# A change to a kernel

A Trainium2 kernel in raw Bass. Each change is traced through the code before it is run; then its result is given, and at the end why.

## The inputs

From the reference program:

~~~python
kernel_name = 'mk_adj_resnorm_d2_adj_r2_f76ee5'
~~~

The reference program's inputs, by name, type and shape:

~~~text
x: float32 [16, 512, 128]
adj: float32 [16, 512, 512]
nodemask: float32 [16, 512]
L0_gnn_weight: float32 [5, 128, 128]
L0_gnn_w_ih: float32 [384, 128]
L0_gnn_w_hh: float32 [384, 128]
L0_gnn_b_ih: float32 [384]
L0_gnn_b_hh: float32 [384]
L1_gnn_W1: float32 [5, 128, 256]
L1_gnn_b1: float32 [5, 256]
L1_gnn_W2: float32 [5, 256, 128]
L1_gnn_b2: float32 [5, 128]
L1_gnn_fusion_w: float32 [5]
~~~

## The kernel

This version passes the check below. Parts that the changes do not touch are left out, as marked.

~~~python
from contextlib import ExitStack
import concourse.bass as bass
from concourse import mybir
ALU = mybir.AluOpType
ACT = mybir.ActivationFunctionType
AX_X = mybir.AxisListType.X
F32 = mybir.dt.float32
F16 = mybir.dt.float16
U32 = mybir.dt.uint32
P = 128
B, N, D = 16, 512, 128
L = 5
NI = N // P
K = B * L
LAST = K - B
GROUPS = [list(range(25)), [0, 1, 2, 3, 4, 5, 6, 7, 8], [0, 9, 10, 11, 12, 13, 14],
          [6, 7, 8, 12, 13, 14], [3, 4, 5, 9, 10, 11]]
G = len(GROUPS)
HID = 256
NH = HID // P
Q = 4
S = P // Q
NC = B // Q
EPS = 1e-5
WSCALE = 1024.0
UNSCALE = 1.0 / WSCALE
MIDDLE = (14, 62)
SEGMENTS = [0, (1, 13), 13, MIDDLE, 62, 63, 64, 65, 66, 67, 68, (69, 77), 77, 78, 79]
TAIL = [80, 81, 82, 83, 84]
def walk(eng, iteration, before=None):
    for seg in SEGMENTS:
        if isinstance(seg, int):
            if before and seg in before:
                before[seg]()
            iteration(seg, seg)
        else:
            with eng.Fori(seg[0], seg[1] - 3, 4) as k0:
                for j in range(4):
                    iteration(k0 + j, seg[0] + j)
    for k in TAIL:
        iteration(k, k)
def graph_of(k):
    return k % B if isinstance(k, int) else (k & (B - 1))
def layer_of(k):
    return k // B if isinstance(k, int) else (k >> 4)
def half(k):
    return k // 2 if isinstance(k, int) else (k >> 1)
def quarter(k):
    return k // 4 if isinstance(k, int) else (k >> 2)
def runs_of(members):
    runs = []
    for m in members:
        if runs and runs[-1][-1] == m - 1:
            runs[-1].append(m)
        else:
            runs.append([m])
    return runs
def one(i):
    return slice(i, i + 1) if isinstance(i, int) else bass.ds(i, 1)
def graph_net_kernel(nc, x, adj, nodemask, weight, w_ih, w_hh, b_ih, b_hh, W1, b1, W2, b2, fusion_w, out):
    ctx = ExitStack()
    with ctx:
        def sb(name, shape, dt):
            return ctx.enter_context(nc.sbuf_tensor(name, shape, dt))
        def pb(name, shape):
            return ctx.enter_context(nc.psum_tensor(name, shape, F32))
        def sem(name):
            return ctx.enter_context(nc.semaphore(name))
        A16 = sb("A16", [P, B, NI, N], F16)
        HT = sb("HT", [P, B, 2, N], F16)
        H = sb("H", [P, B, N], F32)
        AS = sb("AS", [P, 2, NI, N], F32)
        XS = sb("XS", [P, 4, NI, D], F32)
        NAT = sb("NAT", [P, 2, 2, NI, D], F16)
        AG = sb("AG", [P, 2, 2, N], F16)
        HF = sb("HF", [P, 2, N], F32)
        Y = sb("Y", [P, 4, NI, D], F32)
        R = sb("R", [P, N], F32)
        Z = sb("Z", [P, N], F32)
        T = sb("T", [P, N], F32)
        NN = sb("NN", [P, N], F32)
        E = sb("E", [P, N], F32)
        WC = sb("WC", [P, L, 2, 3, D], F16)
        WH = sb("WH", [P, 2, 3, D], F16)
        BRZ = sb("BRZ", [P, 2], F32)
        BHN = sb("BHN", [P, 1], F32)
        IDF = sb("IDF", [P, P], F32)
        ID16 = sb("ID16", [P, P], F16)
        I32 = sb("I32", [P, S], F32)
        rows_m, rows_i, rows_h, rows_1 = 0, B * NI, B * NI + 3, B * NI + 6
        ROWS = sb("ROWS", [rows_1 + G * NH, P], F32)
        COLS = sb("COLS", [P, rows_1 + G * NH], F32)
        MASK = COLS[:, 0:rows_i].rearrange("p (b i) -> p b i", b=B)
        BI = COLS[:, rows_i:rows_h]
        BH = COLS[:, rows_h:rows_1]
        B1 = COLS[:, rows_1:].rearrange("p (g j) -> p g j", g=G)
        ST = sb("ST", [P, NI, 6], F32)
        MV = sb("MV", [P, 4, NI, 2], F32)
        VE = sb("VE", [P, 4, NI + 1], F32)
        RS = sb("RS", [P, 4, NI + 1], F32)
        NB = sb("NB", [P, 4, NI], F32)
        NHALF = sb("NHALF", [P, G * NC], F32)
        BD = sb("BD", [P, G, NC, Q, S], F32)
        X1 = sb("X1", [P, NC, D], F32)
        CM = sb("CM", [P, G, S], F32)
        CMT = sb("CMT", [P, G, S], F32)
        FW = sb("FW", [P, G], F32)
        FS = sb("FS", [P, 4], F32)
        MS = sb("MS", [P, G], F32)
        DEG = sb("DEG", [P, 3, G * NC], F32)
        DG = [DEG[:, i, :] for i in range(3)]
        scr = A16[:, B - 4:B, :, :].rearrange("p b i n -> p (b i n)").bitcast(F32)
        off = [0]
        def scratch(n):
            off[0] += n
            assert off[0] <= 4 * NI * N // 2
            return scr[:, off[0] - n:off[0]]
        WL = scratch(L * D).rearrange("p (l e) -> p l e", l=L)
        WLT = scratch(L * D).rearrange("p (l e) -> p l e", l=L)
        WI = scratch(3 * D).rearrange("p (g e) -> p g e", g=3)
        WHS = scratch(3 * D).rearrange("p (g e) -> p g e", g=3)
        WIT = scratch(3 * D)
        y_flat = Y[:, :, :, :].rearrange("p s i d -> p (s i d)")
        y_end = G * NC * S
        AM = y_flat[:, 0:y_end].rearrange("p (g c m) -> p g c m", g=G, c=NC)
        AT = y_flat[:, y_end:2 * y_end].rearrange("p (g c m) -> p g c m", g=G, c=NC)
        AB = y_flat[:, 2 * y_end:2 * y_end + NC * S].rearrange("p (c m) -> p c m", c=NC)
        AMF = y_flat[:, 0:y_end].rearrange("p (x m) -> p x m", m=S)
# ... lines 129 to 133 left out
        YM = as_flat[:, w_end:w_end + NI * D].rearrange("p (i d) -> p i d", i=NI)
        lateA = A16[:, :, :, :].rearrange("p b i n -> p (b i n)").bitcast(F32)
        YT = lateA[:, 0:G * N].rearrange("p (g n) -> p g n", g=G)
        H1 = lateA[:, G * N:3 * G * N].rearrange("p (g j n) -> p g j n", g=G, j=NH)
        S2 = lateA[:, 3 * G * N:4 * G * N].rearrange("p (g c e) -> p g c e", g=G, c=NC)
        U = lateA[:, 4 * G * N:(4 * G + 2) * N].rearrange("p (s c e) -> p s c e", s=2, c=NC)
        FU = lateA[:, (4 * G + 2) * N:(4 * G + 3) * N].rearrange("p (c e) -> p c e", c=NC)
        ZO = lateA[:, (4 * G + 3) * N:(4 * G + 4) * N].rearrange("p (c e) -> p c e", c=NC)
        pAG = pb("pAG", [P, N])
        pR = pb("pR", [P, N])
        pZ = pb("pZ", [P, N])
        pIN = pb("pIN", [P, N])
        pHN = pb("pHN", [P, N])
        pF = pb("pF", [P, N])
        pT = pb("pT", [P, 2, N])
        ld_x = [sem(f"ld_x{i}") for i in range(4)]
        ld_a = [sem(f"ld_a{i}") for i in range(2)]
        ld_w = sem("ld_w")
        ld_c = sem("ld_c")
        ld_f = sem("ld_f")
        ld_g = sem("ld_g")
        st_y = [sem(f"st_y{i}") for i in range(4)]
# ... lines 156 to 158 left out
        prep_t = sem("prep_t")
        prep_v = sem("prep_v")
        prep_a = sem("prep_a")
        wsplit_l = sem("wsplit_l")
        fw_max = sem("fw_max")
        chain = sem("chain")
        deg_v = sem("deg_v")
        BD_STEPS = 4 + Q
# ... lines 167 to 178 left out
        in_mm = sem("in_mm")
        z_mm = sem("z_mm")
        sig_r = sem("sig_r")
        sig_z = sem("sig_z")
        t_v = sem("t_v")
        u_v = sem("u_v")
        n_a = sem("n_a")
# ... lines 186 to 188 left out
        h_hi = sem("h_hi")
        h_lo = sem("h_lo")
        f_mm = sem("f_mm")
        f_ym = sem("f_ym")
        f_y = sem("f_y")
        f_st = sem("f_st")
# ... lines 195 to 214 left out
        def _(sp):
            def load_x(slot, b):
                sp.dma_start(XS[:, slot, :, :],
                             x[one(b), :, :].rearrange("b (i p) d -> p (b i) d", p=P)).then_inc(ld_x[slot], 16)
            def load_a(slot, b):
                sp.dma_start(AS[:, slot, :, :],
                             adj[one(b), :, :].rearrange("b (i p) n -> p (b i) n", p=P)).then_inc(ld_a[slot], 16)
            load_x(0, 0)
            for row, src in ((rows_m, nodemask.rearrange("b (i p) -> (b i) p", p=P)),
                             (rows_i, b_ih.rearrange("(g p) -> g p", p=P)),
                             (rows_h, b_hh.rearrange("(g p) -> g p", p=P)),
                             (rows_1, b1.rearrange("g (j p) -> (g j) p", p=P))):
                sp.dma_start(ROWS[row:row + src.shape[0], :], src).then_inc(ld_w, 16)
            sp.dma_start(WI, w_ih.rearrange("(g c) d -> c g d", c=P)).then_inc(ld_w, 16)
            sp.dma_start(WHS, w_hh.rearrange("(g c) d -> c g d", c=P)).then_inc(ld_w, 16)
            sp.dma_start(WL, weight.rearrange("l d e -> d l e")).then_inc(ld_w, 16)
            load_a(0, 0)
            sp.dma_start(FW[:, :], fusion_w.partition_broadcast(P)).then_inc(ld_f, 16)
            load_x(1, 1)
            load_x(2, 2)
            load_x(3, 3)
            load_a(1, 1)
            with sp.Fori(2, 11, 4) as b0:
                for j in range(4):
                    sp.wait_ge(a_cast, b0 + j - 1)
                    load_a(j % 2, b0 + j)
                    sp.wait_ge(nat_lo, b0 + j - 1)
                    load_x(j, b0 + j + 2)
            for b in range(14, B):
                sp.wait_ge(a_cast, b - 1)
                load_a(b % 2, b)
            for b in range(4):
                sp.wait_ge(nat_lo, B - 3 + b)
                load_x(b, b)
            sp.wait_ge(a_cast, B)
            sp.dma_start(W1S, W1.rearrange("g d e -> d g e")).then_inc(ld_g, 16)
            sp.dma_start(W2S, W2.rearrange("g (j h) e -> h g j e", j=NH)).then_inc(ld_g, 16)
            sp.dma_start(B2S, b2.partition_broadcast(P)).then_inc(ld_g, 16)
            def store_y(b, slot):
                sp.wait_ge(f_on, b + 1)
                sp.dma_start(out[one(b), S:P, :].rearrange("b p d -> p (b d)"),
                             Y[S:P, slot, 0, :]).then_inc(st_y[slot], 16)
                sp.dma_start(out[one(b), P:N, :].rearrange("b (i p) d -> p (b i) d", p=P),
                             Y[:, slot, 1:NI, :]).then_inc(st_y[slot], 16)
            with sp.Fori(0, B - 7, 4) as f0:
                for j in range(4):
                    store_y(f0 + j, j)
                    sp.wait_ge(st_y[j], 32 * (quarter(f0 + j) + 1))
                    load_x(j, f0 + j + 4)
            for f in range(B - 4, B):
                store_y(f, f % 4)
            for q in range(Q):
                sp.wait_ge(z_o, 1)
                sp.dma_start(out.rearrange("(c q) n d -> q n c d", q=Q)[q, 0:S],
                             ZO[S * q:S * q + S, :, :]).then_inc(st_z, 16)
            for slot in range(4):
                sp.wait_ge(st_y[slot], 32 * (B // 4))
            sp.wait_ge(st_z, 16 * Q)
        @block.gpsimd
        def _(pool):
            nc.gpsimd.memset(IDF[:, :], 0.0).then_inc(ident, 1)
            pool.wait_ge(ident, 1)
            nc.gpsimd.affine_select(out=IDF[:, :], in_=IDF[:, :], compare_op=ALU.not_equal, fill=1.0,
                                    base=0, pattern=[[-1, P]], channel_multiplier=1).then_inc(ident, 1)
            pool.wait_ge(ident, 2)
            nc.gpsimd.tensor_copy(ID16[:, :], IDF[:, :]).then_inc(ident, 1)
            nc.gpsimd.memset(NHALF[:, :], -0.5)
            nc.gpsimd.memset(CM[:, :, :], 0.0).then_inc(masks0, 1)
            pool.wait_ge(masks0, 1)
            for g, members in enumerate(GROUPS):
                for run in runs_of(members):
                    last = nc.gpsimd.memset(CM[:, g, run[0]:run[-1] + 1], 1.0)
            last.then_inc(masks0, 1)
            for q in range(Q):
                pool.dma_start(AB[S * q:S * q + S, :, :],
                               adj.rearrange("(c q) n m -> q n c m", q=Q)[q, 0:S, :, 0:S]).then_inc(ld_c, 16)
            def natural_lo(k, s):
                pool.wait_ge(nat_hi, k + 1)
                nc.gpsimd.tensor_tensor(NAT[:, s % 2, 1, :, :], XS[:, s % 4, :, :], NAT[:, s % 2, 0, :, :],
                                        ALU.subtract).then_inc(nat_lo, 1)
            def iteration(k, s):
                if LAST <= s - 1 < K:
                    pool.wait_ge(n_a, k)
                    pool.wait_ge(h_v, k - 1)
                    nc.gpsimd.tensor_tensor(E[:, :], H[:, one(graph_of(k - 1)), :], NN[:, :],
                                            ALU.subtract).then_inc(d_v, 1)
                if s + 3 < B:
                    natural_lo(k + 3, s + 3)
                if s + 2 < B:
                    b = graph_of(k + 2)
                    pool.wait_ge(t_ev, k + 3)
                    nc.gpsimd.tensor_tensor(H[:, one(b), :], HT[:, one(b), 0, :], HT[:, one(b), 1, :],
                                            ALU.add).then_inc(hm, 1)
                if LAST <= s - 2 < K:
                    f, slot = k - 2 - LAST, (s - 2) % 4
                    pool.wait_ge(f_ym, f + 1)
                    pool.wait_ge(ld_x[slot], 16 * (B // 4) + 16 * (quarter(f) + 1))
                    nc.gpsimd.tensor_tensor(Y[:, slot, :, :], YM[:, :, :], XS[:, slot, :, :],
                                            ALU.add).then_inc(f_y, 1)
                if LAST <= s - 3 < K:
                    f, w = k - 3 - LAST, (s - 3) % 4
                    pool.wait_ge(f_var, f + 1)
                    nc.gpsimd.tensor_tensor(RS[:, w, :], VE[:, w, :], NHALF[:, 0:NI + 1], ALU.pow).then_inc(f_rs, 1)
            natural_lo(0, 0)
            natural_lo(1, 1)
            natural_lo(2, 2)
            for b in range(2):
                pool.wait_ge(t_ev, b + 1)
                nc.gpsimd.tensor_tensor(H[:, b, :], HT[:, b, 0, :], HT[:, b, 1, :], ALU.add).then_inc(hm, 1)
            def prepare_adjacency():
                g_ = nc.gpsimd
                n = [0]
                def link(ins):
                    n[0] += 1
                    ins.then_inc(bd_p, 1)
                    pool.wait_ge(bd_p, n[0])
                pool.wait_ge(ld_c, 16 * Q)
                for g in range(G):
                    last = g_.tensor_tensor(AM[:, g, :, :], AB[:, :, :],
# ... lines 334 to 336 left out
                g_.memset(BD[:, :, :, :, :].rearrange("p g c q s -> p (g c q s)"), 0.0).then_inc(am_p, 1)
                pool.wait_ge(deg_v, 1)
                link(g_.tensor_tensor(DG[1], DG[0], NHALF[:, :], ALU.pow))
                link(g_.tensor_tensor(DG[2], DG[2], DG[1], ALU.mult))
                g_.tensor_tensor(AMF, AMF, DG[2][:, :, None].to_broadcast([P, G * NC, S]), ALU.mult).then_inc(am_p, 1)
                pool.wait_ge(deg_v, 2)
                pool.wait_ge(am_p, 2)
                for q in range(Q):
                    rows = slice(S * q, S * q + S)
# ... lines 346 to 349 left out
            walk(pool, iteration, {62: prepare_adjacency})
            pool.wait_ge(z_v, 3)
            nc.gpsimd.tensor_tensor(RS[:, 0, 0:NC], VE[:, 0, 0:NC], NHALF[:, 0:NC], ALU.pow).then_inc(z_p, 1)
        @block.tensor
        def _(pe):
            mm = nc.tensor.matmul
            pe.wait_ge(ident, 2)
            pe.wait_ge(ld_w, 16 * 7)
            for g in range(3):
                nc.tensor.transpose(pR[:, g * D:(g + 1) * D], WI[:, g, :], IDF[:, :])
            last = None
            for g in range(3):
                last = nc.tensor.transpose(pZ[:, g * D:(g + 1) * D], WHS[:, g, :], IDF[:, :])
            last.then_inc(prep_t, 1)
            for l in range(4):
                nc.tensor.transpose(pIN[:, l * D:(l + 1) * D], WL[:, l, :], IDF[:, :])
            nc.tensor.transpose(pHN[:, 0:D], WL[:, 4, :], IDF[:, :]).then_inc(prep_t, 1)
            rows = ROWS.shape[0]
            nc.tensor.transpose(pF[:, 0:rows], ROWS[:, :], IDF[0:rows, 0:rows]).then_inc(prep_t, 1)
            def transpose_step(k, s):
                if s == 0:
                    pe.wait_ge(ident, 3)
                if s < B:
                    pe.wait_ge(nat_lo, k + 1)
                else:
                    pe.wait_ge(h_lo, k - B + 1)
                if s > 0:
                    pe.wait_ge(t_ev, k)
                b = graph_of(k)
                for h in range(2):
                    for i in range(NI):
                        src = (NAT[:, s % 2, h, i, :] if s < B
                               else HT[:, one(b), h, i * P:(i + 1) * P].rearrange("p b n -> p (b n)"))
                        last = mm(pT[:, h, i * P:(i + 1) * P], src, ID16[:, :], start=True, stop=True)
                last.then_inc(t_mm, 1)
            def aggregate(k, s):
                b = graph_of(k)
                if s < B - 1:
                    pe.wait_ge(nat_lo, k + 1)
                    pe.wait_ge(a_cast, k + 1)
                else:
                    if s == B - 1:
                        pe.wait_ge(nat_lo, B)
                        pe.wait_ge(a_cast, B)
                    pe.wait_ge(t_ev, k + 1)
                if s > 0:
                    pe.wait_ge(ag_lo, k)
                for h in range(2):
                    for i in range(NI):
                        last = mm(pAG[:, :], NAT[:, s % 2, h, i, :], A16[:, one(b), i, :],
                                  start=(h == 0 and i == 0), stop=(h == 1 and i == NI - 1))
                last.then_inc(ag_mm, 1)
            def split_product(bank, w_hi, w_lo, v_hi, v_lo, start, stop):
                mm(bank[:, :], w_hi, v_hi, start=start, stop=False)
                mm(bank[:, :], w_hi, v_lo, start=False, stop=False)
                return mm(bank[:, :], w_lo, v_hi, start=False, stop=stop)
            def gates(k, s, between):
                b = graph_of(k)
                l = layer_of(k) if MIDDLE[0] <= s < MIDDLE[1] else s // B
                ht = [HT[:, one(b), h, :] for h in range(2)]
                pe.wait_ge(t_ev, k + 1)
                if s > 0:
                    pe.wait_ge(t_v, k)
                split_product(pHN, WH[:, 0, 2, :], WH[:, 1, 2, :], ht[0], ht[1], True, True)
                if s > 0:
                    pe.wait_ge(sig_r, k)
                split_product(pR, WH[:, 0, 0, :], WH[:, 1, 0, :], ht[0], ht[1], True, False)
                if s > 0:
                    pe.wait_ge(sig_z, k)
                split_product(pZ, WH[:, 0, 1, :], WH[:, 1, 1, :], ht[0], ht[1], True, False)
                between()
                ag = [AG[:, s % 2, h, :] for h in range(2)]
                def wc(h, g):
                    if isinstance(l, int):
                        return WC[:, l, h, g, :]
                    return WC[:, one(l), h, g, :].rearrange("p l d -> p (l d)")
                pe.wait_ge(ag_lo, k + 1)
                split_product(pR, wc(0, 0), wc(1, 0), ag[0], ag[1], False, True).then_inc(r_mm, 1)
                if s > 0:
                    pe.wait_ge(u_v, k)
                split_product(pIN, wc(0, 2), wc(1, 2), ag[0], ag[1], True, True).then_inc(in_mm, 1)
                split_product(pZ, wc(0, 1), wc(1, 1), ag[0], ag[1], False, True).then_inc(z_mm, 1)
            def back(k, s):
                pe.wait_ge(h_v, k + 1)
                if s > LAST:
                    pe.wait_ge(f_ym, k - LAST)
                for i in range(NI):
                    last = nc.tensor.transpose(pF[:, i * P:(i + 1) * P], HF[:, s % 2, i * P:(i + 1) * P], IDF[:, :])
                last.then_inc(f_mm, 1)
            def iteration(k, s):
                if s + 1 < K:
                    aggregate(k + 1, s + 1)
                if s + 2 < K:
                    transpose_step(k + 2, s + 2)
                if s < K:
                    gates(k, s, lambda: back(k - 2, s - 2) if s - 2 >= LAST else None)
                elif s - 2 < K:
                    back(k - 2, s - 2)
            transpose_step(0, 0)
            transpose_step(1, 1)
            pe.wait_ge(prep_v, 2)
            for l in range(L):
                bank = (pR, pZ)[l % 2]
                if l >= 2:
                    pe.wait_ge(wsplit_l, l - 1)
                mm(bank[:, 0:3 * D], WLT[:, l, :], WIT, start=True, stop=True).then_inc(prep_t, 1)
            pe.wait_ge(wsplit_l, L)
            aggregate(0, 0)
            walk(pe, iteration)
            banks_a, banks_s, banks_d = (pAG, pF), (pHN, pIN), (pT[:, 0, :], pT[:, 1, :])
            def conv_a(g):
                if g >= 2:
                    pe.wait_ge(c_ae, g - 1)
                bank = banks_a[g % 2]
                for c in range(NC):
                    last = mm(bank[:, c * P:(c + 1) * P], X1[:, c, :],
                              BD[:, g, c, :, :].rearrange("p q n -> p (q n)"), start=True, stop=True)
                last.then_inc(c_a, 1)
            def conv_b(g):
                pe.wait_ge(c_ae, g + 1)
                for j, bank in enumerate((pR, pZ)):
                    if g >= 1:
                        pe.wait_ge(c_be, NH * (g - 1) + j + 1)
                    mm(bank[:, :], W1S[:, g, j * P:(j + 1) * P], YT[:, g, :], start=True, stop=True).then_inc(c_b, 1)
            def conv_s(g):
                pe.wait_ge(c_be, NH * (g + 1))
                if g >= 2:
                    pe.wait_ge(c_se, g - 1)
                bank = banks_s[g % 2]
                for c in range(NC):
                    for j in range(NH):
                        last = mm(bank[:, c * P:(c + 1) * P], H1[:, g, j, c * P:(c + 1) * P], W2S[:, g, j, :],
                                  start=(j == 0), stop=(j == NH - 1))
                last.then_inc(c_s, 1)
            def conv_d(g):
                pe.wait_ge(c_se, g + 1)
                if g >= 2:
                    pe.wait_ge(c_u, g - 1)
                bank = banks_d[g % 2]
                for c in range(NC):
                    last = mm(bank[:, c * P:(c + 1) * P], BD[:, g, c, :, :].rearrange("p q n -> p (q n)"),
                              S2[:, g, c, :], start=True, stop=True)
                last.then_inc(c_d, 1)
# ... lines 493 to 500 left out
        def _(act):
            def natural_hi(k, s):
                act.wait_ge(ld_x[s % 4], 16 * (quarter(k) + 1))
                if s >= 2:
                    act.wait_ge(ag_mm, k - 1)
                nc.scalar.activation(NAT[:, s % 2, 0, :, :], XS[:, s % 4, :, :], ACT.Copy).then_inc(nat_hi, 1)
            def evacuate_transpose(k, s):
                act.wait_ge(t_mm, k + 1)
                if s < B:
                    dst = HT[:, one(graph_of(k)), :, :].rearrange("p b h n -> p (b h) n")
                else:
                    act.wait_ge(ag_mm, k - 1)
                    dst = NAT[:, s % 2, :, :, :].rearrange("p h i d -> p h (i d)")
                nc.scalar.activation(dst, pT[:, :, :], ACT.Copy).then_inc(t_ev, 1)
            def aggregated_hi(k, s):
                act.wait_ge(ag_mm, k + 1)
                if s >= 2:
                    act.wait_ge(z_mm, k - 1)
                nc.scalar.activation(AG[:, s % 2, 0, :], pAG[:, :], ACT.Copy).then_inc(ag_hi, 1)
            def state_hi(k, s):
                act.wait_ge(h_v, k + 1)
                b = graph_of(k)
                nc.scalar.activation(HT[:, one(b), 0, :], H[:, one(b), :], ACT.Copy).then_inc(h_hi, 1)
            def normalise(k, s):
                act.wait_ge(f_nb, k - LAST + 1)
                w = s % 4
                for i in range(NI):
                    last = nc.scalar.activation(Y[:, s % 4, i, :], Y[:, s % 4, i, :], ACT.Identity,
                                                bias=NB[:, w, i:i + 1], scale=RS[:, w, i:i + 1])
                last.then_inc(f_on, 1)
            def iteration(k, s):
                if s + 1 < K:
                    aggregated_hi(k + 1, s + 1)
                if s + 2 < K:
                    evacuate_transpose(k + 2, s + 2)
                if s + 3 < B:
                    natural_hi(k + 3, s + 3)
                if LAST <= s - 5 < K:
                    normalise(k - 5, s - 5)
                if s < K:
                    act.wait_ge(r_mm, k + 1)
                    if s > 0:
                        act.wait_ge(t_v, k)
                    nc.scalar.activation(R[:, :], pR[:, :], ACT.Sigmoid, bias=BRZ[:, 0:1], scale=UNSCALE)\
                        .then_inc(sig_r, 1)
                    if 0 <= s - 1 < LAST:
                        state_hi(k - 1, s - 1)
                    act.wait_ge(z_mm, k + 1)
                    if s > 0:
                        act.wait_ge(e_v, k)
                    nc.scalar.activation(Z[:, :], pZ[:, :], ACT.Sigmoid, bias=BRZ[:, 1:2], scale=UNSCALE)\
                        .then_inc(sig_z, 1)
                    act.wait_ge(u_v, k + 1)
                    if s > 0:
                        act.wait_ge(h_v, k)
                    nc.scalar.activation(NN[:, :], T[:, :], ACT.Tanh, bias=BI[:, 2:3], scale=UNSCALE)\
                        .then_inc(n_a, 1)
            natural_hi(0, 0)
            natural_hi(1, 1)
            evacuate_transpose(0, 0)
            evacuate_transpose(1, 1)
            aggregated_hi(0, 0)
            natural_hi(2, 2)
            act.wait_ge(fw_max, 1)
            nc.scalar.activation(FW[:, :], FW[:, :], ACT.Exp, bias=FS[:, 0:1], scale=1.0).then_inc(prep_a, 1)
            act.wait_ge(wsplit_l, L)
            walk(act, iteration)
            for t in range(G + 4):
                if 0 <= t - 1 < G:
                    g = t - 1
                    for j, bank in enumerate((pR, pZ)):
                        act.wait_ge(c_b, NH * g + j + 1)
                        nc.scalar.activation(H1[:, g, j, :], bank[:, :], ACT.Relu, bias=B1[:, g, j:j + 1])\
                            .then_inc(c_be, 1)
                if 0 <= t - 2 < G:
                    g = t - 2
                    act.wait_ge(c_s, g + 1)
                    nc.scalar.activation(S2[:, g, :, :].rearrange("p c e -> p (c e)"), (pHN, pIN)[g % 2][:, :],
                                         ACT.Copy).then_inc(c_se, 1)
        @block.vector
        def _(dve):
            v = nc.vector
            links = [0]
            def link(ins):
                links[0] += 1
                ins.then_inc(chain, 1)
                dve.wait_ge(chain, links[0])
            def cast_adjacency(k, s):
                dve.wait_ge(ld_a[s % 2], 16 * (half(k) + 1))
                v.tensor_scalar(A16[:, one(graph_of(k)), :, :].rearrange("p b i n -> p (b i n)"),
                                AS[:, s % 2, :, :].rearrange("p i n -> p (i n)"), 0.0, None,
                                ALU.not_equal).then_inc(a_cast, 1)
            def aggregated_lo(k, s):
                dve.wait_ge(ag_hi, k + 1)
                v.tensor_tensor(AG[:, s % 2, 1, :], pAG[:, :], AG[:, s % 2, 0, :], ALU.subtract).then_inc(ag_lo, 1)
            dve.wait_ge(prep_t, 1)
            v.tensor_copy(WIT, pR[:, 0:3 * D])
            whh = pZ[:, 0:3 * D].rearrange("p (g d) -> p g d", g=3)
            link(v.tensor_scalar(WH[:, 0, :, :], whh, WSCALE, None, ALU.mult))
            v.scalar_tensor_tensor(out=WH[:, 1, :, :], in0=whh, scalar=WSCALE, in1=WH[:, 0, :, :],
                                   op0=ALU.mult, op1=ALU.subtract)
            dve.wait_ge(prep_t, 2)
            v.tensor_copy(WLT[:, 0:4, :].rearrange("p l d -> p (l d)"), pIN[:, :]).then_inc(prep_v, 1)
            v.tensor_copy(WLT[:, 4, :], pHN[:, 0:D]).then_inc(prep_v, 1)
            dve.wait_ge(prep_t, 3)
            link(v.tensor_copy(COLS[:, :], pF[:, 0:COLS.shape[1]]))
            v.tensor_tensor(BRZ[:, :], BI[:, 0:2], BH[:, 0:2], ALU.add)
            v.tensor_scalar(BHN[:, :], BH[:, 2:3], WSCALE, None, ALU.mult)
            cast_adjacency(0, 0)
            for l in range(L):
                dve.wait_ge(prep_t, 4 + l)
                src = (pR, pZ)[l % 2][:, 0:3 * D].rearrange("p (g d) -> p g d", g=3)
                link(v.tensor_scalar(WC[:, l, 0, :, :], src, WSCALE, None, ALU.mult))
                v.scalar_tensor_tensor(out=WC[:, l, 1, :, :], in0=src, scalar=WSCALE, in1=WC[:, l, 0, :, :],
                                       op0=ALU.mult, op1=ALU.subtract).then_inc(wsplit_l, 1)
            aggregated_lo(0, 0)
            cast_adjacency(1, 1)
            cast_adjacency(2, 2)
            for q in range(Q):
                v.tensor_copy(I32[S * q:S * q + S, :], IDF[S * q:S * q + S, S * q:S * q + S])
            dve.wait_ge(ld_f, 16)
            link(v.tensor_reduce(FS[:, 1:2], FW[:, :], AX_X, ALU.max))
            v.tensor_scalar(FS[:, 0:1], FS[:, 1:2], -1.0, None, ALU.mult).then_inc(fw_max, 1)
            dve.wait_ge(prep_a, 1)
            link(v.tensor_reduce(FS[:, 2:3], FW[:, :], AX_X, ALU.add))
            link(v.reciprocal(FS[:, 3:4], FS[:, 2:3]))
            link(v.tensor_scalar(FW[:, :], FW[:, :], FS[:, 3:4], None, ALU.mult))
            def iteration(k, s):
                if 0 <= s - 1 < K:
                    j, b = k - 1, graph_of(k - 1)
                    h_in = H[:, one(b), :]
                    h_out = H[:, one(b), :] if s - 1 < LAST else HF[:, (s - 1) % 2, :]
                    if s - 1 < LAST:
                        dve.wait_ge(n_a, j + 1)
                    if s < B - 1:
                        dve.wait_ge(hm, B if s == B - 2 else j + 1)
                    if s - 1 < LAST:
                        v.tensor_tensor(E[:, :], h_in, NN[:, :], ALU.subtract).then_inc(d_v, 1)
                if s + 1 < K:
                    aggregated_lo(k + 1, s + 1)
                if 0 <= s - 1 < K:
                    dve.wait_ge(d_v, j + 1)
                    dve.wait_ge(sig_z, j + 1)
                    v.tensor_tensor(E[:, :], E[:, :], Z[:, :], ALU.mult).then_inc(e_v, 1)
                if s + 3 < B:
                    cast_adjacency(k + 3, s + 3)
                if 0 <= s - 1 < K:
                    dve.wait_ge(e_v, j + 1)
                    if s - 1 >= LAST + 2:
                        dve.wait_ge(f_mm, j - LAST - 1)
                    v.tensor_tensor(h_out, E[:, :], NN[:, :], ALU.add).then_inc(h_v, 1)
                if LAST <= s - 2 < K:
                    f = k - 2 - LAST
                    dve.wait_ge(f_mm, f + 1)
                    if s - 2 > LAST:
                        dve.wait_ge(f_y, f)
                    v.tensor_tensor(YM[:, :, :], pF[:, :].rearrange("p (i d) -> p i d", i=NI),
                                    MASK[:, one(f), :].rearrange("p b i -> p i b").to_broadcast([P, NI, D]), ALU.mult).then_inc(f_ym, 1)
                if LAST <= s - 3 < K:
                    f = k - 3 - LAST
                    dve.wait_ge(f_y, f + 1)
                    for i in range(NI):
                        last = v.bn_stats(ST[:, i, :], Y[:, (s - 3) % 4, i, :])
                    last.then_inc(f_st, 1)
                    dve.wait_ge(f_st, f + 1)
                if LAST <= s - 4 < K:
                    f, w, n = k - 4 - LAST, (s - 4) % 4, (s - 4) % 4
                    dve.wait_ge(f_rs, f + 1)
                    v.scalar_tensor_tensor(out=NB[:, w, :], in0=MV[:, w, :, 0], scalar=-1.0, in1=RS[:, w, 0:NI],
                                           op0=ALU.mult, op1=ALU.mult)
                    v.tensor_scalar(X1[S * n:S * n + S, one(quarter(f)), :], Y[0:S, n, 0:1, :],
                                    MV[0:S, w, 0, 0:1], RS[0:S, w, NI:NI + 1],
                                    ALU.subtract, ALU.mult).then_inc(f_nb, 1)
                if LAST <= s - 3 < K:
                    f, w = k - 3 - LAST, (s - 3) % 4
# ... lines 676 to 678 left out
                    dve.wait_ge(f_mv, f + 1)
                    v.tensor_scalar(VE[:, w, 0:NI], MV[:, w, :, 1], 1.0 + EPS, EPS * EPS, ALU.mult, ALU.add)
                    v.tensor_scalar(VE[:, w, NI:NI + 1], MV[:, w, 0:1, 1], EPS, None, ALU.add).then_inc(f_var, 1)
                if s < K:
                    dve.wait_ge(sig_r, k + 1)
                    if s > 0:
                        dve.wait_ge(n_a, k)
                    v.scalar_tensor_tensor(out=T[:, :], in0=pHN[:, :], scalar=BHN[:, 0:1], in1=R[:, :],
                                           op0=ALU.add, op1=ALU.mult).then_inc(t_v, 1)
                if 0 <= s - 1 < LAST:
                    b = graph_of(k - 1)
                    dve.wait_ge(h_hi, k)
                    v.tensor_tensor(HT[:, one(b), 1, :], H[:, one(b), :], HT[:, one(b), 0, :],
                                    ALU.subtract).then_inc(h_lo, 1)
                if s < K:
                    dve.wait_ge(t_v, k + 1)
                    dve.wait_ge(in_mm, k + 1)
                    v.tensor_tensor(T[:, :], pIN[:, :], T[:, :], ALU.add).then_inc(u_v, 1)
            def sum_degrees():
                dve.wait_ge(am_p, 1)
                link(v.tensor_reduce(DG[0], AMF, AX_X, ALU.add))
                link(v.tensor_scalar(DG[2], DG[0], 0.0, None, ALU.is_equal))
                v.tensor_tensor(DG[0], DG[0], DG[2], ALU.add)
                link(v.tensor_scalar(DG[1], DG[2], -1.0, 1.0, ALU.mult, ALU.add))
                v.tensor_copy(DG[2], DG[1]).then_inc(deg_v, 1)
            def transpose_adjacency():
                dve.wait_ge(am_p, 2)
                v.transpose(AT.rearrange("p g c m -> p (g c m)").bitcast(U32),
                            AM.rearrange("p g c m -> p (g c m)").bitcast(U32)).then_inc(deg_v, 1)
                link(v.transpose(CMT[:, :, :].bitcast(U32).rearrange("p g s -> p (g s)"),
                                 CM[:, :, :].bitcast(U32).rearrange("p g s -> p (g s)")))
                v.tensor_tensor(MS[:, :], FW[:, :], CMT[:, :, 0], ALU.mult)
            walk(dve, iteration, {63: sum_degrees, 64: transpose_adjacency})
            for t in range(G + 4):
                if 0 <= t < G:
                    dve.wait_ge(c_a, t + 1)
                    v.tensor_copy(YT[:, t, :], (pAG, pF)[t % 2][:, :]).then_inc(c_ae, 1)
                if 0 <= t - 3 < G:
                    g = t - 3
                    dve.wait_ge(c_d, g + 1)
                    u = U[:, g % 2, :, :]
                    v.tensor_tensor(u, pT[:, g % 2, :].rearrange("p (c e) -> p c e", c=NC),
                                    B2S[:, g:g + 1, :].to_broadcast([P, NC, D]), ALU.add).then_inc(c_u, 1)
                    dve.wait_ge(c_u, g + 1)
                    v.tensor_scalar(u, u, 0.0, MS[:, g:g + 1], ALU.max, ALU.mult).then_inc(c_m, 1)
                    dve.wait_ge(c_m, g + 1)
                    if g > 0:
                        dve.wait_ge(c_f, g)
                    v.tensor_tensor(FU, X1[:, :, :] if g == 0 else FU, u, ALU.add).then_inc(c_f, 1)
            dve.wait_ge(c_f, G)
            for c in range(NC):
# ... lines 730 to 742 left out
_INS = ['x', 'adj', 'nodemask', 'L0_gnn_weight', 'L0_gnn_w_ih', 'L0_gnn_w_hh', 'L0_gnn_b_ih', 'L0_gnn_b_hh',
        'L1_gnn_W1', 'L1_gnn_b1', 'L1_gnn_W2', 'L1_gnn_b2', 'L1_gnn_fusion_w']
def kernel(**inputs):
# ... lines 746 to 750 left out
    for name in _INS:
        a = _np.ascontiguousarray(inputs[name])
        arrays[f"in_{name}_dram"] = a
        args.append(nc.dram_tensor(f"in_{name}_dram", a.shape, mybir.dt.from_np(a.dtype), kind="ExternalInput").ap())
    args.append(nc.dram_tensor("out_dram", (B, N, D), F32, kind="ExternalOutput").ap())
# ... lines 756 to 759 left out
~~~

## The check

Each version is built for the chip and then run in the instruction-level simulator with its race detector on. The run must end, and the outputs must be finite and agree with the reference within bounds. A version can fail by a data race, a semaphore race, a deadlock, NaN or inf, wrong values, a read of memory that it has not written, or a refusal by the build. The simulator fills memory that was never written with NaN and refuses most reads of bytes that still belong to an earlier tile.

## Change 1, to the kernel above

~~~diff
--- before.py
+++ after.py
@@ -146,9 +146,11 @@
         pHN = pb("pHN", [P, N])
         pF = pb("pF", [P, N])
         pT = pb("pT", [P, 2, N])
+        MERGE = (pR, pF, pHN)
         ld_x = [sem(f"ld_x{i}") for i in range(4)]
         ld_a = [sem(f"ld_a{i}") for i in range(2)]
         ld_w = sem("ld_w")
+        ld_r = sem("ld_r")
         ld_c = sem("ld_c")
         ld_f = sem("ld_f")
         ld_g = sem("ld_g")
@@ -160,6 +162,8 @@
         prep_v = sem("prep_v")
         prep_a = sem("prep_a")
         wsplit_l = sem("wsplit_l")
+        w_hi = sem("w_hi")
+        cols_v = sem("cols_v")
         fw_max = sem("fw_max")
         chain = sem("chain")
         deg_v = sem("deg_v")
@@ -219,18 +223,15 @@
             def load_a(slot, b):
                 sp.dma_start(AS[:, slot, :, :],
                              adj[one(b), :, :].rearrange("b (i p) n -> p (b i) n", p=P)).then_inc(ld_a[slot], 16)
-            load_x(0, 0)
+            sp.dma_start(WI, w_ih.rearrange("(g c) d -> c g d", c=P)).then_inc(ld_w, 16)
+            sp.dma_start(WHS, w_hh.rearrange("(g c) d -> c g d", c=P)).then_inc(ld_w, 16)
+            sp.dma_start(WL, weight.rearrange("l d e -> d l e")).then_inc(ld_w, 16)
+            load_a(0, 0)
             for row, src in ((rows_m, nodemask.rearrange("b (i p) -> (b i) p", p=P)),
                              (rows_i, b_ih.rearrange("(g p) -> g p", p=P)),
                              (rows_h, b_hh.rearrange("(g p) -> g p", p=P)),
                              (rows_1, b1.rearrange("g (j p) -> (g j) p", p=P))):
-                sp.dma_start(ROWS[row:row + src.shape[0], :], src).then_inc(ld_w, 16)
-            sp.dma_start(WI, w_ih.rearrange("(g c) d -> c g d", c=P)).then_inc(ld_w, 16)
-            sp.dma_start(WHS, w_hh.rearrange("(g c) d -> c g d", c=P)).then_inc(ld_w, 16)
-            sp.dma_start(WL, weight.rearrange("l d e -> d l e")).then_inc(ld_w, 16)
-            load_a(0, 0)
-            sp.dma_start(FW[:, :], fusion_w.partition_broadcast(P)).then_inc(ld_f, 16)
-            load_x(1, 1)
+                sp.dma_start(ROWS[row:row + src.shape[0], :], src).then_inc(ld_r, 16)
             load_x(2, 2)
             load_x(3, 3)
             load_a(1, 1)
@@ -246,6 +247,9 @@
             for b in range(4):
                 sp.wait_ge(nat_lo, B - 3 + b)
                 load_x(b, b)
+            for q in range(Q):
+                sp.dma_start(AB[S * q:S * q + S, :, :],
+                             adj.rearrange("(c q) n m -> q n c m", q=Q)[q, 0:S, :, 0:S]).then_inc(ld_c, 16)
             sp.wait_ge(a_cast, B)
             sp.dma_start(W1S, W1.rearrange("g d e -> d g e")).then_inc(ld_g, 16)
             sp.dma_start(W2S, W2.rearrange("g (j h) e -> h g j e", j=NH)).then_inc(ld_g, 16)
@@ -285,9 +289,6 @@
                 for run in runs_of(members):
                     last = nc.gpsimd.memset(CM[:, g, run[0]:run[-1] + 1], 1.0)
             last.then_inc(masks0, 1)
-            for q in range(Q):
-                pool.dma_start(AB[S * q:S * q + S, :, :],
-                               adj.rearrange("(c q) n m -> q n c m", q=Q)[q, 0:S, :, 0:S]).then_inc(ld_c, 16)
             def natural_lo(k, s):
                 pool.wait_ge(nat_hi, k + 1)
                 nc.gpsimd.tensor_tensor(NAT[:, s % 2, 1, :, :], XS[:, s % 4, :, :], NAT[:, s % 2, 0, :, :],
@@ -354,7 +355,7 @@
         def _(pe):
             mm = nc.tensor.matmul
             pe.wait_ge(ident, 2)
-            pe.wait_ge(ld_w, 16 * 7)
+            pe.wait_ge(ld_w, 16 * 3)
             for g in range(3):
                 nc.tensor.transpose(pR[:, g * D:(g + 1) * D], WI[:, g, :], IDF[:, :])
             last = None
@@ -364,8 +365,6 @@
             for l in range(4):
                 nc.tensor.transpose(pIN[:, l * D:(l + 1) * D], WL[:, l, :], IDF[:, :])
             nc.tensor.transpose(pHN[:, 0:D], WL[:, 4, :], IDF[:, :]).then_inc(prep_t, 1)
-            rows = ROWS.shape[0]
-            nc.tensor.transpose(pF[:, 0:rows], ROWS[:, :], IDF[0:rows, 0:rows]).then_inc(prep_t, 1)
             def transpose_step(k, s):
                 if s == 0:
                     pe.wait_ge(ident, 3)
@@ -445,16 +444,21 @@
                     gates(k, s, lambda: back(k - 2, s - 2) if s - 2 >= LAST else None)
                 elif s - 2 < K:
                     back(k - 2, s - 2)
-            transpose_step(0, 0)
+            pe.wait_ge(prep_v, 1)
+            for l in range(L):
+                if l == 2:
+                    pe.wait_ge(prep_v, 2)
+                if l >= 3:
+                    pe.wait_ge(wsplit_l, l - 2)
+                mm(MERGE[l % 3][:, 0:3 * D], WLT[:, l, :], WIT, start=True, stop=True).then_inc(prep_t, 1)
+                if l == 1:
+                    transpose_step(0, 0)
             transpose_step(1, 1)
-            pe.wait_ge(prep_v, 2)
-            for l in range(L):
-                bank = (pR, pZ)[l % 2]
-                if l >= 2:
-                    pe.wait_ge(wsplit_l, l - 1)
-                mm(bank[:, 0:3 * D], WLT[:, l, :], WIT, start=True, stop=True).then_inc(prep_t, 1)
-            pe.wait_ge(wsplit_l, L)
+            pe.wait_ge(ld_r, 16 * 4)
+            rows = ROWS.shape[0]
+            nc.tensor.transpose(pF[:, 0:rows], ROWS[:, :], IDF[0:rows, 0:rows]).then_inc(prep_t, 1)
             aggregate(0, 0)
+            pe.wait_ge(cols_v, 1)
             walk(pe, iteration)
             banks_a, banks_s, banks_d = (pAG, pF), (pHN, pIN), (pT[:, 0, :], pT[:, 1, :])
             def conv_a(g):
@@ -535,14 +539,15 @@
                     evacuate_transpose(k + 2, s + 2)
                 if s + 3 < B:
                     natural_hi(k + 3, s + 3)
-                if LAST <= s - 5 < K:
-                    normalise(k - 5, s - 5)
                 if s < K:
                     act.wait_ge(r_mm, k + 1)
                     if s > 0:
                         act.wait_ge(t_v, k)
                     nc.scalar.activation(R[:, :], pR[:, :], ACT.Sigmoid, bias=BRZ[:, 0:1], scale=UNSCALE)\
                         .then_inc(sig_r, 1)
+                if LAST <= s - 5 < K:
+                    normalise(k - 5, s - 5)
+                if s < K:
                     if 0 <= s - 1 < LAST:
                         state_hi(k - 1, s - 1)
                     act.wait_ge(z_mm, k + 1)
@@ -555,15 +560,25 @@
                         act.wait_ge(h_v, k)
                     nc.scalar.activation(NN[:, :], T[:, :], ACT.Tanh, bias=BI[:, 2:3], scale=UNSCALE)\
                         .then_inc(n_a, 1)
+            act.dma_start(FW[:, :], fusion_w.partition_broadcast(P)).then_inc(ld_f, 16)
+            for b in range(2):
+                act.dma_start(XS[:, b, :, :], x[b, :, :].rearrange("(i p) d -> p i d", p=P)).then_inc(ld_x[b], 16)
+            act.wait_ge(fw_max, 1)
+            nc.scalar.activation(FW[:, :], FW[:, :], ACT.Exp, bias=FS[:, 0:1], scale=1.0).then_inc(prep_a, 1)
             natural_hi(0, 0)
             natural_hi(1, 1)
+            act.wait_ge(prep_t, 1)
+            nc.scalar.activation(WH[:, 0, :, :].rearrange("p g d -> p (g d)"), pZ[:, 0:3 * D], ACT.Copy,
+                                 scale=WSCALE).then_inc(w_hi, 1)
+            for l in range(L):
+                act.wait_ge(prep_t, 3 + l)
+                nc.scalar.activation(WC[:, l, 0, :, :].rearrange("p g d -> p (g d)"), MERGE[l % 3][:, 0:3 * D],
+                                     ACT.Copy, scale=WSCALE).then_inc(w_hi, 1)
             evacuate_transpose(0, 0)
             evacuate_transpose(1, 1)
             aggregated_hi(0, 0)
             natural_hi(2, 2)
-            act.wait_ge(fw_max, 1)
-            nc.scalar.activation(FW[:, :], FW[:, :], ACT.Exp, bias=FS[:, 0:1], scale=1.0).then_inc(prep_a, 1)
-            act.wait_ge(wsplit_l, L)
+            act.wait_ge(cols_v, 1)
             walk(act, iteration)
             for t in range(G + 4):
                 if 0 <= t - 1 < G:
@@ -593,31 +608,6 @@
             def aggregated_lo(k, s):
                 dve.wait_ge(ag_hi, k + 1)
                 v.tensor_tensor(AG[:, s % 2, 1, :], pAG[:, :], AG[:, s % 2, 0, :], ALU.subtract).then_inc(ag_lo, 1)
-            dve.wait_ge(prep_t, 1)
-            v.tensor_copy(WIT, pR[:, 0:3 * D])
-            whh = pZ[:, 0:3 * D].rearrange("p (g d) -> p g d", g=3)
-            link(v.tensor_scalar(WH[:, 0, :, :], whh, WSCALE, None, ALU.mult))
-            v.scalar_tensor_tensor(out=WH[:, 1, :, :], in0=whh, scalar=WSCALE, in1=WH[:, 0, :, :],
-                                   op0=ALU.mult, op1=ALU.subtract)
-            dve.wait_ge(prep_t, 2)
-            v.tensor_copy(WLT[:, 0:4, :].rearrange("p l d -> p (l d)"), pIN[:, :]).then_inc(prep_v, 1)
-            v.tensor_copy(WLT[:, 4, :], pHN[:, 0:D]).then_inc(prep_v, 1)
-            dve.wait_ge(prep_t, 3)
-            link(v.tensor_copy(COLS[:, :], pF[:, 0:COLS.shape[1]]))
-            v.tensor_tensor(BRZ[:, :], BI[:, 0:2], BH[:, 0:2], ALU.add)
-            v.tensor_scalar(BHN[:, :], BH[:, 2:3], WSCALE, None, ALU.mult)
-            cast_adjacency(0, 0)
-            for l in range(L):
-                dve.wait_ge(prep_t, 4 + l)
-                src = (pR, pZ)[l % 2][:, 0:3 * D].rearrange("p (g d) -> p g d", g=3)
-                link(v.tensor_scalar(WC[:, l, 0, :, :], src, WSCALE, None, ALU.mult))
-                v.scalar_tensor_tensor(out=WC[:, l, 1, :, :], in0=src, scalar=WSCALE, in1=WC[:, l, 0, :, :],
-                                       op0=ALU.mult, op1=ALU.subtract).then_inc(wsplit_l, 1)
-            aggregated_lo(0, 0)
-            cast_adjacency(1, 1)
-            cast_adjacency(2, 2)
-            for q in range(Q):
-                v.tensor_copy(I32[S * q:S * q + S, :], IDF[S * q:S * q + S, S * q:S * q + S])
             dve.wait_ge(ld_f, 16)
             link(v.tensor_reduce(FS[:, 1:2], FW[:, :], AX_X, ALU.max))
             v.tensor_scalar(FS[:, 0:1], FS[:, 1:2], -1.0, None, ALU.mult).then_inc(fw_max, 1)
@@ -625,6 +615,31 @@
             link(v.tensor_reduce(FS[:, 2:3], FW[:, :], AX_X, ALU.add))
             link(v.reciprocal(FS[:, 3:4], FS[:, 2:3]))
             link(v.tensor_scalar(FW[:, :], FW[:, :], FS[:, 3:4], None, ALU.mult))
+            dve.wait_ge(prep_t, 1)
+            v.tensor_copy(WIT, pR[:, 0:3 * D])
+            dve.wait_ge(prep_t, 2)
+            v.tensor_copy(WLT[:, 0:4, :].rearrange("p l d -> p (l d)"), pIN[:, :]).then_inc(prep_v, 1)
+            v.tensor_copy(WLT[:, 4, :], pHN[:, 0:D])
+            def split_lo(dst_hi, dst_lo, bank):
+                src = bank[:, 0:3 * D].rearrange("p (g d) -> p g d", g=3)
+                return v.scalar_tensor_tensor(out=dst_lo, in0=src, scalar=WSCALE, in1=dst_hi,
+                                              op0=ALU.mult, op1=ALU.subtract)
+            dve.wait_ge(w_hi, 1)
+            split_lo(WH[:, 0, :, :], WH[:, 1, :, :], pZ).then_inc(prep_v, 1)
+            for l in range(L):
+                dve.wait_ge(w_hi, 2 + l)
+                split_lo(WC[:, l, 0, :, :], WC[:, l, 1, :, :], MERGE[l % 3]).then_inc(wsplit_l, 1)
+                if l == 1:
+                    cast_adjacency(0, 0)
+            dve.wait_ge(prep_t, 3 + L)
+            link(v.tensor_copy(COLS[:, :], pF[:, 0:COLS.shape[1]]))
+            v.tensor_tensor(BRZ[:, :], BI[:, 0:2], BH[:, 0:2], ALU.add)
+            v.tensor_scalar(BHN[:, :], BH[:, 2:3], WSCALE, None, ALU.mult).then_inc(cols_v, 1)
+            aggregated_lo(0, 0)
+            cast_adjacency(1, 1)
+            cast_adjacency(2, 2)
+            for q in range(Q):
+                v.tensor_copy(I32[S * q:S * q + S, :], IDF[S * q:S * q + S, S * q:S * q + S])
             def iteration(k, s):
                 if 0 <= s - 1 < K:
                     j, b = k - 1, graph_of(k - 1)
@@ -638,17 +653,32 @@
                         v.tensor_tensor(E[:, :], h_in, NN[:, :], ALU.subtract).then_inc(d_v, 1)
                 if s + 1 < K:
                     aggregated_lo(k + 1, s + 1)
+                if LAST <= s - 3 < K:
+                    f = k - 3 - LAST
+                    dve.wait_ge(f_y, f + 1)
+                    for i in range(NI):
+                        last = v.bn_stats(ST[:, i, :], Y[:, (s - 3) % 4, i, :])
+                    last.then_inc(f_st, 1)
                 if 0 <= s - 1 < K:
                     dve.wait_ge(d_v, j + 1)
                     dve.wait_ge(sig_z, j + 1)
                     v.tensor_tensor(E[:, :], E[:, :], Z[:, :], ALU.mult).then_inc(e_v, 1)
-                if s + 3 < B:
-                    cast_adjacency(k + 3, s + 3)
                 if 0 <= s - 1 < K:
                     dve.wait_ge(e_v, j + 1)
                     if s - 1 >= LAST + 2:
                         dve.wait_ge(f_mm, j - LAST - 1)
                     v.tensor_tensor(h_out, E[:, :], NN[:, :], ALU.add).then_inc(h_v, 1)
+                if s < K:
+                    dve.wait_ge(sig_r, k + 1)
+                    if s > 0:
+                        dve.wait_ge(n_a, k)
+                    v.scalar_tensor_tensor(out=T[:, :], in0=pHN[:, :], scalar=BHN[:, 0:1], in1=R[:, :],
+                                           op0=ALU.add, op1=ALU.mult).then_inc(t_v, 1)
+                if 0 <= s - 1 < LAST:
+                    b = graph_of(k - 1)
+                    dve.wait_ge(h_hi, k)
+                    v.tensor_tensor(HT[:, one(b), 1, :], H[:, one(b), :], HT[:, one(b), 0, :],
+                                    ALU.subtract).then_inc(h_lo, 1)
                 if LAST <= s - 2 < K:
                     f = k - 2 - LAST
                     dve.wait_ge(f_mm, f + 1)
@@ -656,13 +686,14 @@
                         dve.wait_ge(f_y, f)
                     v.tensor_tensor(YM[:, :, :], pF[:, :].rearrange("p (i d) -> p i d", i=NI),
                                     MASK[:, one(f), :].rearrange("p b i -> p i b").to_broadcast([P, NI, D]), ALU.mult).then_inc(f_ym, 1)
+                if s < K:
+                    dve.wait_ge(t_v, k + 1)
+                    dve.wait_ge(in_mm, k + 1)
+                    v.tensor_tensor(T[:, :], pIN[:, :], T[:, :], ALU.add).then_inc(u_v, 1)
+                if s + 3 < B:
+                    cast_adjacency(k + 3, s + 3)
                 if LAST <= s - 3 < K:
-                    f = k - 3 - LAST
-                    dve.wait_ge(f_y, f + 1)
-                    for i in range(NI):
-                        last = v.bn_stats(ST[:, i, :], Y[:, (s - 3) % 4, i, :])
-                    last.then_inc(f_st, 1)
-                    dve.wait_ge(f_st, f + 1)
+                    dve.wait_ge(f_st, k - 2 - LAST)
                 if LAST <= s - 4 < K:
                     f, w, n = k - 4 - LAST, (s - 4) % 4, (s - 4) % 4
                     dve.wait_ge(f_rs, f + 1)
@@ -679,21 +710,6 @@
                     dve.wait_ge(f_mv, f + 1)
                     v.tensor_scalar(VE[:, w, 0:NI], MV[:, w, :, 1], 1.0 + EPS, EPS * EPS, ALU.mult, ALU.add)
                     v.tensor_scalar(VE[:, w, NI:NI + 1], MV[:, w, 0:1, 1], EPS, None, ALU.add).then_inc(f_var, 1)
-                if s < K:
-                    dve.wait_ge(sig_r, k + 1)
-                    if s > 0:
-                        dve.wait_ge(n_a, k)
-                    v.scalar_tensor_tensor(out=T[:, :], in0=pHN[:, :], scalar=BHN[:, 0:1], in1=R[:, :],
-                                           op0=ALU.add, op1=ALU.mult).then_inc(t_v, 1)
-                if 0 <= s - 1 < LAST:
-                    b = graph_of(k - 1)
-                    dve.wait_ge(h_hi, k)
-                    v.tensor_tensor(HT[:, one(b), 1, :], H[:, one(b), :], HT[:, one(b), 0, :],
-                                    ALU.subtract).then_inc(h_lo, 1)
-                if s < K:
-                    dve.wait_ge(t_v, k + 1)
-                    dve.wait_ge(in_mm, k + 1)
-                    v.tensor_tensor(T[:, :], pIN[:, :], T[:, :], ALU.add).then_inc(u_v, 1)
             def sum_degrees():
                 dve.wait_ge(am_p, 1)
                 link(v.tensor_reduce(DG[0], AMF, AX_X, ALU.add))
~~~

### Trace

1. Hunks in diff order.
- `MERGE = (pR, pF, pHN)`; new semaphores `ld_r`, `w_hi`, `cols_v`.
- SP: WI, WHS, WL and `load_a(0, 0)` go first; the four ROWS loads move to `ld_r`; FW and x slots 0 and 1 leave SP; the AB loads arrive from the Pool queue, after the `nat_lo` waits.
- PE: `ld_w` falls to 48; the ROWS transpose into pF moves behind the merges; the merges rotate over three banks; `wait_ge(wsplit_l, L)` goes and `cols_v` arrives.
- ACT: issues the FW and x loads, runs Exp early, writes WH high and WC high with `w_hi`; `normalise` moves after the R sigmoid.
- DVE: the preparation is reordered around `split_lo`; in `iteration` the bn_stats, T, HT low, YM and cast blocks change place.

2. Loads. Three DMAs raise `ld_w` to 48 and PE waits for 48. Four raise `ld_r` to 64 and PE waits `16 * 4`. FW raises `ld_f` by 16. Each `ld_x[0]` and `ld_x[1]` gets one ACT load. Could SP's next load into slot 0 mix with ACT's on one semaphore? SP first runs `sp.wait_ge(nat_lo, b0 + j - 1)`, which for b0=2, j=0 is 1; `natural_lo(0)` follows nat_hi 1, which follows `ld_x[0]` at 16. That wait closes it.

3. AB lies in y_flat, and the four loads still total 64 on `ld_c`. In the printed lines Y's bytes are first written by Pool late, from `prepare_adjacency` at 62, so moving the AB loads later in the first layer meets no earlier writer. The reader waits `ld_c, 16 * Q`. SP issues them once nat_lo reaches 16, which Pool reaches in its early iterations, before `prepare_adjacency` at 62. No cycle.

4. Start of ACT and DVE. ACT waits fw_max 1; DVE's first work is `ld_f` 16, max and the negation, which raises fw_max. DVE then waits prep_a 1, which ACT's Exp raises. ACT issued the FW DMA before its wait. No deadlock; FS columns keep their chain links.

5. PE preparation, by number. WI goes to pR, WHS to pZ (prep_t 1), WL to pIN and pHN (prep_t 2). prep_v 1 comes from the WLT 0:4 copy, which follows the WIT copy in DVE's queue.
- l=0 writes pR: the WIT copy has read it. prep_t 3.
- l=1 writes pF, not yet used. prep_t 4. Then `transpose_step(0, 0)` needs nat_lo 1, fed by `natural_hi(0, 0)`, which ACT runs before its WH step.
- l=2 writes pHN and waits prep_v 2, raised by the WH split, after the WLT[4] copy read pHN. prep_t 5.
- l=3 writes pR after wsplit_l 1: the DVE split of l=0 is done, and it had waited w_hi 2, so ACT has read pR as well. prep_t 6.
- l=4 writes pF after wsplit_l 2, likewise for l=1. prep_t 7.
ACT's waits `3 + l` match 3..7, and DVE's `2 + l` match w_hi 2..6. The counts agree, and no cycle appears.

6. What orders the reads of l=4 in pF with the next write to pF? The next writer is `nc.tensor.transpose(pF[:, 0:rows], ROWS[:, :], ...)`. The readers of l=4 are ACT's WC activation (w_hi 6) and DVE's `split_lo(WC[:, 4, 0], WC[:, 4, 1], MERGE[1])`, that is pF, which raises wsplit_l to 5. PE's waits between the l=4 matmul and the ROWS transpose are those of `transpose_step(1, 1)`, nat_lo 2 and t_ev 1, and then `ld_r` 64.

7. Does t_ev 1 cover them? `evacuate_transpose(0, 0)` follows all five WC activations in ACT's queue, and ACT is strict FIFO by the Trainium skill's TensorE page, so the ACT read is covered. It waits only for t_mm 1, long since raised; it does not wait for DVE. nat_lo 2 comes from Pool after nat_hi 2, again with no DVE step, and `ld_r` is a DMA. The old `pe.wait_ge(wsplit_l, L)` is removed and `cols_v` is waited only after the ROWS transpose and `aggregate(0, 0)`. PE's last observation of wsplit_l is 2 (for l=4). Nothing orders DVE's split of l=4 before the PE write.

8. Is the overlap reachable? After wsplit_l 2, DVE runs `cast_adjacency(0, 0)`, with its wait on `ld_a[0]`, over 2048 elements, then splits l=2, 3 and 4. l=4 on PE needs only wsplit_l 2, so PE and ACT can finish l=4 while DVE is still in the cast. ACT then evacuates, PE runs eight transposing matmuls and writes 101 columns of pF (rows = 64+3+3+10 = 80 counted properly). DVE may still have to read all 384 columns for l=4.

9. Correction to step 8: rows_1 is 64+6=70 and G*NH is 10, so 80 columns are written, all inside the 384 read. The bytes overlap, and it is the same bank in any case. The Trainium skill's PSUM page says that a TensorE write and a VectorE read in one bank and quadrant at once raise a collision and return wrong data to the reader. If the write lands first, WC low of layer 4 is also computed from ROWS data.

10. Remaining preparation. COLS copy waits prep_t 8 = `3 + L`, after the ROWS transpose. BRZ and BHN precede `cols_v`, which ACT and PE wait for before `walk`. Gates thus start after all splits, so pR, pZ and pHN are free. B1 and BI are in COLS, covered. ACT writes PSUM nowhere here, and its reads of pZ, pR, pF and pHN into F16 SBUF are legal.

11. `iteration` on DVE. `f_st` wait k-2-LAST equals f+1 for f=k-3-LAST. bn_stats at s needs f_y of f; its f_ym came in DVE's iteration s-1, and Pool waits n_a and h_v from earlier trips only. T needs sig_r k+1, hence r_mm, hence `back(k-2)`, which waits f_ym of the former trip: satisfied. YM then waits f_mm already raised. ACT's `normalise(k-5)` waits f_nb of DVE iteration k-1. The bn_aggr lines are left out. No cycle found.

12. Weighing. The steady-state reorder and the DMA moves hold by their waits. The missing order between DVE's l=4 split and the ROWS transpose on pF stands on every schedule as an unordered read and write, whatever the timing. Corrupted WC low values or a bank conflict would be consequences of it. The forecast is a data race on pF during preparation, caught by the detector before any value is compared.

Verdict before the run: it fails with a data race (chance of passing: 4 in 100).

### Result

The version failed with a data race.

~~~text
PsumBankConflict: PSUM bank conflict (core 0): PE WRITE(pF) and the earlier DVE READ(pF) both use PSUM bank 5, partitions 0-31, and nothing orders them: the earlier instruction is DVE instruction #15 and engine PE is only synchronized with DVE instructions through #11.
Prior Instruction I-3762 : DVE TensorScalarPtr wait:S[w_hi]>=6 out=[dt.float16@WC_set+3456:[[3840, 128], [1, 384]]] in=[dt.float32@pF_set:[[512, 128], [1, 384]], 1024, dt.float16@WC_set+3072:[[3840, 128], [1, 384]]] op0=AluOpType.mult reverse0=False op1=AluOpType.subtract reverse1=False apply_transpose=False is_tensor_scalar_addr=False is_scalar_tensor_tensor=True is_tensor_tensor_scan=False negate_second_output=False  update:S[wsplit_l]++1
Current Instruction I-712 :  PE Matmult wait:S[ld_r]>=64 out=[dt.float32@pF_set:[[512, 128], [1, 80]]] in=[dt.float32@IDF_set:[[128, 80], [1, 80]], dt.float32@ROWS_set:[[128, 80], [1, 128]]] start_tensor_calc=True stop_tensor_calc=True is_transpose=True tile_size=(128, 128) tile_position=(0, 0)  update:S[prep_t]++1
~~~

## Trying a fix

Steps 6 and 7 found it. The message's DVE read of `pF`, `w_hi` >= 6 and `WC_set+3456`, is the l=4 `split_lo`. The PE write, `ld_r` >= 64 and 80 columns, is the ROWS transpose. PE knows DVE only through #11; the read is #15.

~~~diff
--- before.py
+++ after.py
@@ -455,4 +455,5 @@
                     transpose_step(0, 0)
             transpose_step(1, 1)
+            pe.wait_ge(wsplit_l, L)
             pe.wait_ge(ld_r, 16 * 4)
             rows = ROWS.shape[0]
~~~

`wsplit_l` reaches 5 only when the l=4 split is done, so its read of `pF` then precedes the ROWS transpose. The split needs `w_hi` 6, from a merge that PE has already issued, and the intervening cast needs only its load, so no cycle arises. The other bank reuses in the preparation have waits. A second fault in the reordered loop or in left-out lines is the remaining risk, and a small one. Chance of passing: 88 in 100.

The patched version passed the check.

The run confirms that waiting for `wsplit_l` at `L` before the ROWS transpose removes the conflict and leaves no other failure in the simulator; the patched version was not run on a chip. The patch cures the fault. It gives up the overlap of the last splits with the ROWS transpose and, behind it in PE's queue, `aggregate(0, 0)`. The reordered loop and the moved loads were not tested alone.

## Why change 1 failed

Where engines read a PSUM bank, the same partitions of that bank may be rewritten by another engine only after each of those reads has finished, and a wait that covers only ACT's read leaves DVE's read unordered. Before the change the ROWS transpose used `pF` ahead of merges that stayed in `pR` and `pZ`. A run on a chip could be harmed: the PSUM page of the Trainium skill says such an overlap returns wrong data and raises an error. Whether the two overlap in time on a chip was not measured.

The trace in hindsight. The forecast was right; steps 6 and 7 decided it.

Step 7 says `nat_lo` 2 comes "again with no DVE step". That is false: `natural_hi(1, 1)` follows ACT's `wait_ge(fw_max, 1)`, raised by DVE's second instruction, long before the fifteenth, so the finding stands. Step 8's "101 columns" is wrong; 64+3+3+10 is 80, as step 9 says and the message prints. Step 11's "YM then waits f_mm already raised" is too wide: it follows from T's wait for `sig_r`, and T does not run in trips 80 and 81. There YM itself waits for PE's `back`, whose `h_v` and `f_ym` counts come from DVE's earlier trips, so no cycle arises.

The patched version keeps the reordered loop and the moved loads and passes, which agrees with steps 3 and 11 in the simulator. Step 11 partly rests on left-out bn_aggr lines.

To carry over. When the order in which PSUM banks are reused changes, or a wait such as `wait_ge(wsplit_l, L)` is removed or moved, list every reader of the last use of each bank and check that the next writer is ordered after each engine's read, directly or through a chain of waits.
